# Rescheduling of the event plan around the hand-over from attention to the FFN, and of the router, output and bias events across FFN tiles

A Trainium2 kernel in raw Bass, reviewed for correctness before it was run.

## The reference

~~~python
import numpy as np
import jax
import jax.numpy as jnp
def _softmax(x, axis=-1):
    return jax.nn.softmax(x, axis=axis)
def _gelu(x):
    return jax.nn.gelu(x, approximate=True)
def _silu(x):
    return jax.nn.silu(x)
def _sigmoid(x):
    return jax.nn.sigmoid(x)
def _layernorm(x, axis=-1, eps=1e-05):
    m = jnp.mean(x, axis=axis, keepdims=True)
    v = jnp.var(x, axis=axis, keepdims=True)
    return (x - m) / jnp.sqrt(v + eps)
def _scatter_add(tgt, idx, src, axis=0):
    return tgt.at[idx].add(src)
def _segment_sum(src, seg, n):
    return jax.ops.segment_sum(src, seg, n)
kernel_name = 'mk_adaln_d1_jaxref_r8_e7967e'
def setup_inputs(seed: int=0):
    np.random.seed(seed)
    _w = jnp.asarray
    def _L0_attn_setup():
        import jax, jax.numpy as jnp
        import numpy as np
        key = jax.random.key(seed)
        ks = jax.random.split(key, 5)
        B, S, D = (1, 512, 256)
        H, Dh = (16, 128)
        scale = 1.0 / np.sqrt(D).astype(np.float32)
        return {'x': jax.random.normal(ks[0], (B, S, D), dtype=jnp.float32), 'W_K': jax.random.normal(ks[1], (H, Dh, D), dtype=jnp.float32) * scale, 'W_Q': jax.random.normal(ks[2], (H, Dh, D), dtype=jnp.float32) * scale, 'W_V': jax.random.normal(ks[3], (H, Dh, D), dtype=jnp.float32) * scale, 'W_O': jax.random.normal(ks[4], (D, H * Dh), dtype=jnp.float32) * scale}
    _L0_attn_in = _L0_attn_setup()
    def _L0_ffn_setup():
        import jax, jax.numpy as jnp
        import numpy as np
        COST_LAMBDA = 1e-07
        HID = [128, 256, 384, 512, 128, 256, 384, 512]
        TOP_K = 2
        def _gelu(v):
            return jax.nn.gelu(v, approximate=False)
        def _forward(x, down_w, down_b, up_w, up_b, router_w, router_b, shared_w1, shared_b1, shared_w2, shared_b2, core_w, core_b, expert_params):
            E = len(expert_params)
            h = x @ down_w + down_b
            cost = jnp.array([w1.shape[0] * w1.shape[1] + w2.shape[0] * w2.shape[1] for w1, _, w2, _ in expert_params], jnp.float32)
            logits = x @ router_w + router_b - COST_LAMBDA * cost
            probs = jax.nn.softmax(logits, axis=-1)
            topv, topi = jax.lax.top_k(probs, TOP_K)
            gate = jax.nn.softmax(topv, axis=-1)
            out = jnp.zeros_like(h)
            for k in range(TOP_K):
                mask = jax.nn.one_hot(topi[..., k], E, dtype=h.dtype)
                acc = jnp.zeros_like(h)
                for e, (w1, b1, w2, b2) in enumerate(expert_params):
                    hm = h * mask[..., e:e + 1]
                    acc = acc + (_gelu(_gelu(hm) @ w1 + b1) @ w2 + b2)
                out = out + acc * gate[..., k:k + 1]
            out = out + 0.1 * (_gelu(_gelu(h) @ shared_w1 + shared_b1) @ shared_w2 + shared_b2)
            out = out @ up_w + up_b
            out = out + (_gelu(x) @ core_w + core_b)
            return out
        key = jax.random.key(seed)
        ks = iter(jax.random.split(key, 80))
        def W(shape):
            return jax.random.normal(next(ks), shape, jnp.float32) * 0.02
        B, T, D, L = (4, 256, 256, 128)
        inp = {'x': jax.random.normal(next(ks), (B, T, D), jnp.float32)}
        inp['down_w'] = W((D, L))
        inp['down_b'] = jnp.zeros((L,), jnp.float32)
        inp['up_w'] = W((L, D))
        inp['up_b'] = jnp.zeros((D,), jnp.float32)
        inp['router_w'] = W((D, len(HID)))
        inp['router_b'] = jnp.zeros((len(HID),), jnp.float32)
        inp['shared_w1'] = W((L, L))
        inp['shared_b1'] = jnp.zeros((L,), jnp.float32)
        inp['shared_w2'] = W((L, L))
        inp['shared_b2'] = jnp.zeros((L,), jnp.float32)
        inp['core_w'] = W((D, D))
        inp['core_b'] = jnp.zeros((D,), jnp.float32)
        for e, h in enumerate(HID):
            inp[f'e{e}_w1'] = W((L, h))
            inp[f'e{e}_b1'] = jnp.zeros((h,), jnp.float32)
            inp[f'e{e}_w2'] = W((h, L))
            inp[f'e{e}_b2'] = jnp.zeros((L,), jnp.float32)
        return inp
    _L0_ffn_in = _L0_ffn_setup()
    _L0_c = _w((lambda *s: np.random.randn(*s).astype(np.float32) * 0.05)(4, 256))
    _L0_wmod = _w((lambda *s: np.random.randn(*s).astype(np.float32) * 0.05)(256, 6 * 256) * 256 ** (-0.5))
    _d = {'L0_attn_x': _L0_attn_in['x'], 'L0_attn_W_K': _L0_attn_in['W_K'], 'L0_attn_W_Q': _L0_attn_in['W_Q'], 'L0_attn_W_V': _L0_attn_in['W_V'], 'L0_attn_W_O': _L0_attn_in['W_O'], 'L0_ffn_down_w': _L0_ffn_in['down_w'], 'L0_ffn_down_b': _L0_ffn_in['down_b'], 'L0_ffn_up_w': _L0_ffn_in['up_w'], 'L0_ffn_up_b': _L0_ffn_in['up_b'], 'L0_ffn_router_w': _L0_ffn_in['router_w'], 'L0_ffn_router_b': _L0_ffn_in['router_b'], 'L0_ffn_shared_w1': _L0_ffn_in['shared_w1'], 'L0_ffn_shared_b1': _L0_ffn_in['shared_b1'], 'L0_ffn_shared_w2': _L0_ffn_in['shared_w2'], 'L0_ffn_shared_b2': _L0_ffn_in['shared_b2'], 'L0_ffn_core_w': _L0_ffn_in['core_w'], 'L0_ffn_core_b': _L0_ffn_in['core_b'], 'L0_ffn_e0_w1': _L0_ffn_in['e0_w1'], 'L0_ffn_e0_b1': _L0_ffn_in['e0_b1'], 'L0_ffn_e0_w2': _L0_ffn_in['e0_w2'], 'L0_ffn_e0_b2': _L0_ffn_in['e0_b2'], 'L0_ffn_e1_w1': _L0_ffn_in['e1_w1'], 'L0_ffn_e1_b1': _L0_ffn_in['e1_b1'], 'L0_ffn_e1_w2': _L0_ffn_in['e1_w2'], 'L0_ffn_e1_b2': _L0_ffn_in['e1_b2'], 'L0_ffn_e2_w1': _L0_ffn_in['e2_w1'], 'L0_ffn_e2_b1': _L0_ffn_in['e2_b1'], 'L0_ffn_e2_w2': _L0_ffn_in['e2_w2'], 'L0_ffn_e2_b2': _L0_ffn_in['e2_b2'], 'L0_ffn_e3_w1': _L0_ffn_in['e3_w1'], 'L0_ffn_e3_b1': _L0_ffn_in['e3_b1'], 'L0_ffn_e3_w2': _L0_ffn_in['e3_w2'], 'L0_ffn_e3_b2': _L0_ffn_in['e3_b2'], 'L0_ffn_e4_w1': _L0_ffn_in['e4_w1'], 'L0_ffn_e4_b1': _L0_ffn_in['e4_b1'], 'L0_ffn_e4_w2': _L0_ffn_in['e4_w2'], 'L0_ffn_e4_b2': _L0_ffn_in['e4_b2'], 'L0_ffn_e5_w1': _L0_ffn_in['e5_w1'], 'L0_ffn_e5_b1': _L0_ffn_in['e5_b1'], 'L0_ffn_e5_w2': _L0_ffn_in['e5_w2'], 'L0_ffn_e5_b2': _L0_ffn_in['e5_b2'], 'L0_ffn_e6_w1': _L0_ffn_in['e6_w1'], 'L0_ffn_e6_b1': _L0_ffn_in['e6_b1'], 'L0_ffn_e6_w2': _L0_ffn_in['e6_w2'], 'L0_ffn_e6_b2': _L0_ffn_in['e6_b2'], 'L0_ffn_e7_w1': _L0_ffn_in['e7_w1'], 'L0_ffn_e7_b1': _L0_ffn_in['e7_b1'], 'L0_ffn_e7_w2': _L0_ffn_in['e7_w2'], 'L0_ffn_e7_b2': _L0_ffn_in['e7_b2'], 'L0_c': _L0_c, 'L0_wmod': _L0_wmod}
    _x0 = _d['L0_attn_x']
    _d['L0_attn_x'] = jax.random.normal(jax.random.fold_in(jax.random.key(seed), 1), (4, 512, 256), dtype=_x0.dtype)
    del _x0
    return _d
def reference(L0_attn_x, L0_attn_W_K, L0_attn_W_Q, L0_attn_W_V, L0_attn_W_O, L0_ffn_down_w, L0_ffn_down_b, L0_ffn_up_w, L0_ffn_up_b, L0_ffn_router_w, L0_ffn_router_b, L0_ffn_shared_w1, L0_ffn_shared_b1, L0_ffn_shared_w2, L0_ffn_shared_b2, L0_ffn_core_w, L0_ffn_core_b, L0_ffn_e0_w1, L0_ffn_e0_b1, L0_ffn_e0_w2, L0_ffn_e0_b2, L0_ffn_e1_w1, L0_ffn_e1_b1, L0_ffn_e1_w2, L0_ffn_e1_b2, L0_ffn_e2_w1, L0_ffn_e2_b1, L0_ffn_e2_w2, L0_ffn_e2_b2, L0_ffn_e3_w1, L0_ffn_e3_b1, L0_ffn_e3_w2, L0_ffn_e3_b2, L0_ffn_e4_w1, L0_ffn_e4_b1, L0_ffn_e4_w2, L0_ffn_e4_b2, L0_ffn_e5_w1, L0_ffn_e5_b1, L0_ffn_e5_w2, L0_ffn_e5_b2, L0_ffn_e6_w1, L0_ffn_e6_b1, L0_ffn_e6_w2, L0_ffn_e6_b2, L0_ffn_e7_w1, L0_ffn_e7_b1, L0_ffn_e7_w2, L0_ffn_e7_b2, L0_c, L0_wmod):
    def _L0_attn_ref(x, W_K, W_Q, W_V, W_O):
        import jax, jax.numpy as jnp
        import numpy as np
        b, pos, d_model = x.shape
        d_head = W_K.shape[1]
        k = jnp.einsum('ihd,bpd->biph', W_K, x)
        q = jnp.einsum('ihd,bpd->biph', W_Q, x)
        v = jnp.einsum('ihd,bpd->biph', W_V, x)
        scores = jnp.einsum('biph,biqh->biqp', k, q)
        mask = jnp.tril(jnp.ones((pos, pos), dtype=x.dtype))
        masked = scores * mask - jnp.float32(10000000000.0) * (1.0 - mask)
        attn = jax.nn.softmax(masked / jnp.sqrt(jnp.float32(d_head)), axis=-1)
        z = jnp.einsum('biqp,biph->biqh', attn, v)
        z_flat = jnp.transpose(z, (0, 2, 1, 3)).reshape(b, pos, -1)
        out = jnp.einsum('df,bqf->bqd', W_O, z_flat)
        return out
    def _L0_ffn_ref(x, down_w, down_b, up_w, up_b, router_w, router_b, shared_w1, shared_b1, shared_w2, shared_b2, core_w, core_b, e0_w1, e0_b1, e0_w2, e0_b2, e1_w1, e1_b1, e1_w2, e1_b2, e2_w1, e2_b1, e2_w2, e2_b2, e3_w1, e3_b1, e3_w2, e3_b2, e4_w1, e4_b1, e4_w2, e4_b2, e5_w1, e5_b1, e5_w2, e5_b2, e6_w1, e6_b1, e6_w2, e6_b2, e7_w1, e7_b1, e7_w2, e7_b2):
        import jax, jax.numpy as jnp
        import numpy as np
        COST_LAMBDA = 1e-07
        HID = [128, 256, 384, 512, 128, 256, 384, 512]
        TOP_K = 2
        def _gelu(v):
            return jax.nn.gelu(v, approximate=False)
        def _forward(x, down_w, down_b, up_w, up_b, router_w, router_b, shared_w1, shared_b1, shared_w2, shared_b2, core_w, core_b, expert_params):
            E = len(expert_params)
            h = x @ down_w + down_b
            cost = jnp.array([w1.shape[0] * w1.shape[1] + w2.shape[0] * w2.shape[1] for w1, _, w2, _ in expert_params], jnp.float32)
            logits = x @ router_w + router_b - COST_LAMBDA * cost
            probs = jax.nn.softmax(logits, axis=-1)
            topv, topi = jax.lax.top_k(probs, TOP_K)
            gate = jax.nn.softmax(topv, axis=-1)
            out = jnp.zeros_like(h)
            for k in range(TOP_K):
                mask = jax.nn.one_hot(topi[..., k], E, dtype=h.dtype)
                acc = jnp.zeros_like(h)
                for e, (w1, b1, w2, b2) in enumerate(expert_params):
                    hm = h * mask[..., e:e + 1]
                    acc = acc + (_gelu(_gelu(hm) @ w1 + b1) @ w2 + b2)
                out = out + acc * gate[..., k:k + 1]
            out = out + 0.1 * (_gelu(_gelu(h) @ shared_w1 + shared_b1) @ shared_w2 + shared_b2)
            out = out @ up_w + up_b
            out = out + (_gelu(x) @ core_w + core_b)
            return out
        ep = [(e0_w1, e0_b1, e0_w2, e0_b2), (e1_w1, e1_b1, e1_w2, e1_b2), (e2_w1, e2_b1, e2_w2, e2_b2), (e3_w1, e3_b1, e3_w2, e3_b2), (e4_w1, e4_b1, e4_w2, e4_b2), (e5_w1, e5_b1, e5_w2, e5_b2), (e6_w1, e6_b1, e6_w2, e6_b2), (e7_w1, e7_b1, e7_w2, e7_b2)]
        return _forward(x, down_w, down_b, up_w, up_b, router_w, router_b, shared_w1, shared_b1, shared_w2, shared_b2, core_w, core_b, ep)
    x = L0_attn_x
    mod = (_silu(L0_c) @ L0_wmod).reshape(L0_c.shape[0], 6, 1, -1)
    sa, ca, ga, sb, cb, gb = (mod[:, 0], mod[:, 1], mod[:, 2], mod[:, 3], mod[:, 4], mod[:, 5])
    ga = (2 * (ga >= 0) - 1) * jnp.maximum(jnp.abs(ga), 0.25)
    gb = (2 * (gb >= 0) - 1) * jnp.maximum(jnp.abs(gb), 0.25)
    h = _layernorm(x, axis=-1) * (1 + ca) + sa
    x = x + ga * _L0_attn_ref(h, L0_attn_W_K, L0_attn_W_Q, L0_attn_W_V, L0_attn_W_O)
    h = _layernorm(x, axis=-1) * (1 + cb) + sb
    x = x + gb * _L0_ffn_ref(h, L0_ffn_down_w, L0_ffn_down_b, L0_ffn_up_w, L0_ffn_up_b, L0_ffn_router_w, L0_ffn_router_b, L0_ffn_shared_w1, L0_ffn_shared_b1, L0_ffn_shared_w2, L0_ffn_shared_b2, L0_ffn_core_w, L0_ffn_core_b, L0_ffn_e0_w1, L0_ffn_e0_b1, L0_ffn_e0_w2, L0_ffn_e0_b2, L0_ffn_e1_w1, L0_ffn_e1_b1, L0_ffn_e1_w2, L0_ffn_e1_b2, L0_ffn_e2_w1, L0_ffn_e2_b1, L0_ffn_e2_w2, L0_ffn_e2_b2, L0_ffn_e3_w1, L0_ffn_e3_b1, L0_ffn_e3_w2, L0_ffn_e3_b2, L0_ffn_e4_w1, L0_ffn_e4_b1, L0_ffn_e4_w2, L0_ffn_e4_b2, L0_ffn_e5_w1, L0_ffn_e5_b1, L0_ffn_e5_w2, L0_ffn_e5_b2, L0_ffn_e6_w1, L0_ffn_e6_b1, L0_ffn_e6_w2, L0_ffn_e6_b2, L0_ffn_e7_w1, L0_ffn_e7_b1, L0_ffn_e7_w2, L0_ffn_e7_b2)
    return x
_drawn_inputs = setup_inputs
def setup_inputs(seed=0):
    import zlib
    import numpy as np
    out = dict(_drawn_inputs(seed))
    spreads = {'L0_ffn_down_b': (0.0, 0.8),
     'L0_ffn_up_b': (0.0, 0.337),
     'L0_ffn_router_b': (0.0, 0.8),
     'L0_ffn_shared_b1': (0.0, 0.8),
     'L0_ffn_shared_b2': (0.0, 0.8),
     'L0_ffn_core_b': (0.0, 0.311),
     'L0_ffn_e0_b1': (0.0, 0.8),
     'L0_ffn_e0_b2': (0.0, 0.8),
     'L0_ffn_e1_b1': (0.0, 0.8),
     'L0_ffn_e1_b2': (0.0, 0.8),
     'L0_ffn_e2_b1': (0.0, 0.8),
     'L0_ffn_e2_b2': (0.0, 0.8),
     'L0_ffn_e3_b1': (0.0, 0.8),
     'L0_ffn_e3_b2': (0.0, 0.8),
     'L0_ffn_e4_b1': (0.0, 0.8),
     'L0_ffn_e4_b2': (0.0, 0.8),
     'L0_ffn_e5_b1': (0.0, 0.8),
     'L0_ffn_e5_b2': (0.0, 0.8),
     'L0_ffn_e6_b1': (0.0, 0.8),
     'L0_ffn_e6_b2': (0.0, 0.8),
     'L0_ffn_e7_b1': (0.0, 0.8),
     'L0_ffn_e7_b2': (0.0, 0.8)}
    factors = {'L0_ffn_down_w': 8.0,
     'L0_ffn_up_w': 3.494,
     'L0_ffn_router_w': 8.0,
     'L0_ffn_shared_w1': 8.0,
     'L0_ffn_shared_w2': 8.0,
     'L0_ffn_e0_w1': 8.0,
     'L0_ffn_e0_w2': 8.0,
     'L0_ffn_e1_w1': 8.0,
     'L0_ffn_e1_w2': 8.0,
     'L0_ffn_e2_w1': 8.0,
     'L0_ffn_e2_w2': 8.0,
     'L0_ffn_e3_w1': 8.0,
     'L0_ffn_e3_w2': 8.0,
     'L0_ffn_e4_w1': 8.0,
     'L0_ffn_e4_w2': 8.0,
     'L0_ffn_e5_w1': 8.0,
     'L0_ffn_e5_w2': 8.0,
     'L0_ffn_e6_w1': 8.0,
     'L0_ffn_e6_w2': 8.0,
     'L0_ffn_e7_w1': 8.0,
     'L0_ffn_e7_w2': 8.0}
    for name, (base, spread) in spreads.items():
        noise = np.random.default_rng([zlib.crc32(name.encode()), seed]).standard_normal(out[name].shape)
        drawn = base * np.exp(spread * noise) if base else spread * noise
        out[name] = jnp.asarray(drawn.astype(out[name].dtype))
    for name, factor in factors.items():
        out[name] = (out[name] * factor).astype(out[name].dtype)
    return out
~~~

## The kernel before

This version passed the check below.

Parts that the change does not touch are left out, as marked.

~~~python
from contextlib import ExitStack
import concourse.bass as bass
from concourse import mybir
F32 = mybir.dt.float32
F32R = mybir.dt.float32r
U32 = mybir.dt.uint32
ALU = mybir.AluOpType
ACT = mybir.ActivationFunctionType
AX = mybir.AxisListType
B, S, D, H, DH = 4, 512, 256, 16, 128
NU = B * H
NG = 4
HID = [128, 256, 384, 512, 128, 256, 384, 512]
NC = sum(HID) // 128
ORDER = [3, 2, 0, 1, 4, 5, 6, 7]
PLACE = [n for n, e in enumerate(ORDER) for _ in range(HID[e] // 128)]
LAG = 4
FIRST_ACC = 6
EULER = 2.718281828459045
WARM = 60, 16, 12
INV = 1.0 / float(DH) ** 0.5
BIG = 3.0e38
F_W1, F_DOWN, F_CORE, F_SH1, F_SH2, F_UP, F_RT = 0, 2560, 2816, 3328, 3456, 3584, 3840
F_END = 3856
W2_END = NC * 128
C_ID, C_MASK, C_EXM, C_IOTA, C_COST, C_RB, C_ONE, C_END = 0, 128, 640, 800, 808, 816, 824, 832
B_DOWN, B_SH1, B_B1, B_SH2, B_END = 0, 1, 2, 22, 23
P_OFF = [0, 128, 384, 768]
S_AT = [(1, 0), (2, 256), (1, 128), (0, 0)]
S_ORDER = [(1, [0, 2]), (0, [3]), (2, [1])]
T_BLK = [(0, 4), (4, 3), (8, 2), (7, 1)]
def unit(u):
    return u // 16, (u % 16) // 4, u % 4
def attention_plan():
# ... lines 35 to 39 left out
    for b in (1, 2, 3):
        i = (0, 2, 5)[b - 1]
        if b == 1:
            put(pre, i, ("h", b, 0))
            put(post, i, ("h", b, 1))
            continue
        fill[i] = [[("st", b, 0)], [("st", b, 1)], [("st", b, 2)], [("st", b, 3)]]
        fill[i + 1] = [[("nm", b, 0)], [("nm", b, 1)]]
        put(post, i + 1, ("h", b, 0))
        put(post, i + 2, ("h", b, 1))
    for n in range(4, 16):
        put(pre, 16 * (n // 4 - 1) + 5 + 2 * (n % 4), ("wh", n))
    for n in range(16, 20):
        put(pre, 34 + n, ("wh", n))
    for b in range(2):
        fill[54 + 4 * b] = [[("st", B + b, k)] for k in range(4)]
        fill[55 + 4 * b] = [[("nm", B + b, 0)], [("nm", B + b, 1)]]
        put(post, 55 + 4 * b, ("h2", b, 0))
        put(post, 56 + 4 * b, ("h2", b, 1))
    put(post, 60, ("wh", 20))
    plan = [("mod0",)] + [("st", 0, k) for k in range(4)] + [
        ("silu",), ("nb", 0), ("nm", 0, 0), ("nm", 0, 1), ("mod",), ("wh", 0), ("ld", 2),
        ("h", 0, 0), ("h", 0, 1), ("wh", 1), ("ld", 3),
        ("q", 0), ("st", 1, 0), ("st", 1, 1), ("k", 0), ("wh", 2), ("ld", 4), ("S", 0), ("st", 1, 2), ("st", 1, 3),
        ("q", 1), ("ri", 0), ("k", 1), ("norm", 0), ("nb", 1), ("ty", 0), ("nm", 1, 0), ("nm", 1, 1), ("v", 0, 0),
        ("mg",), ("tr", 0), ("S", 1), ("q", 2), ("ri", 1), ("k", 2), ("norm", 1), ("ty", 1), ("pt", 0), ("mh",), ("v", 0, 1),
        ("wh", 3), ("tr", 1)]
    loads = {0: [5]}
    for i, events in pre.items():
        for ev in events:
            if ev[0] == "wh":
                loads.setdefault(i + 1, []).append(ev[1] + 2)
    for i in range(NU - 3):
        steps = list(fill.get(i, []))
        def add(*events):
            for ev in events:
                plan.append(ev)
                if steps and ev[0] in ("S", "q", "wo", "z", "v"):
                    plan.extend(steps.pop(0))
        add(("S", i + 2), ("q", i + 3), ("ri", i + 2), ("k", i + 3), ("norm", i + 2))
        if i >= 2:
            add(("wo", i // 2 - 1, i % 2))
        add(("ty", i + 2), ("v", i // 2 + 1, i % 2), ("pt", i + 1))
        add(*pre.get(i, []))
        add(("z", i), ("tr", i + 2))
        plan += [("ld", n) for n in loads.get(i, [])]
        plan += [ev for group in steps for ev in group]
        plan += post.get(i, [])
    u = NU - 1
    plan += [("S", u), ("wo", u // 2 - 2, 1), ("v", u // 2, 1), ("ex", u), ("ri", u), ("r", 0), ("rs", 0, 1),
             ("rs", 0, 2), ("pt", u - 1), ("ra",), ("wx", u // 2 - 2, 1), ("b1",)] + [("rs", 0, k) for k in range(3, 10)] + [
             ("dn", 0), ("z", u - 2)]
    return plan + [("norm", u), ("ty", u), ("tr", u), ("z", u - 1), ("ld", 22)]
def ffn_plan():
    last = NU // 2 - 1
    at = {}
    def put(t, j, *events):
        at.setdefault((t, j), []).extend(events)
    def router(b, steps, weights):
        first, exps, rest = steps
        put(*first, ("r", b))
        put(first[0], first[1] + 1, ("rs", b, 1), ("rs", b, 2))
        for c in range(4):
            put(exps[0], exps[1] + c, ("rp", b, c))
        for k, j in enumerate(rest[1], 3):
            put(rest[0], j, ("rs", b, k))
        put(*weights, ("wt", b))
    put(0, 0, ("rs", 0, 10), ("rs", 0, 11), ("rs", 0, 12))
    put(0, 1, ("wo", last - 1, 0), ("rs", 0, 13), ("rs", 0, 14))
    put(0, 2, ("wo", last - 1, 1), ("wh", 21))
    put(0, 3, ("pt", NU - 1), ("wt", 0), ("wl", 0), ("wl", 1), ("wl", 2))
    put(0, 4, ("wh", 22))
    router(1, ((0, 5), (0, 7), (0, (11, 11, 11, 12, 12, 14, 14, 16, 16, 16, 17, 17))), (0, 19))
    put(0, 6, ("z", NU - 1))
    put(0, 7, ("st", 6, 0), ("st", 6, 1))
    put(0, 8, ("wo", last, 0), ("st", 6, 2), ("st", 6, 3))
    put(0, 9, ("wo", last, 1), ("wl", 3), ("nb", 6))
    put(0, 10, ("nm", 6, 0))
    put(0, 11, ("nm", 6, 1), ("d0", 0))
    put(0, 12, ("d0", 1))
    put(0, 13, ("dn", 1))
    put(0, 14, ("h2", 2, 0), ("d0", 2))
    put(0, 15, ("h2", 2, 1), ("st", 7, 0))
    put(0, 16, ("st", 7, 1), ("st", 7, 2))
    put(0, 17, ("st", 7, 3), ("dta", 0))
    put(0, 18, ("nb", 7), ("dta", 1))
    put(0, 19, ("nm", 7, 0), ("dta", 2))
    put(0, 20, ("nm", 7, 1))
    put(1, 0, ("dt",))
    put(1, 3, ("h2", 3, 0))
    put(1, 4, ("h2", 3, 1), ("D", 0))
    put(1, 5, ("hs", 0, 0))
    put(1, 7, ("gx", 0, 0), ("hs", 0, 1))
    put(1, 9, ("gx", 0, 1))
    late = 14, 14, 14, 15, 15, 16, 16, 18, 18, 18, 19, 19
    router(2, ((1, 5), (1, 8), (1, late)), (2, 0))
    router(3, ((2, 4), (2, 5), (2, late)), (3, 0))
    for t in range(1, B):
        first = t == 1
        put(t, 0, ("xb", t - 1))
        put(t, 3, ("D", t))
        put(t, 6, ("o", t - 1))
        put(t, 11 if first else 7, ("up", t - 1, 0))
        put(t, 12 if first else 8, ("up", t - 1, 1))
        put(t, 12 if first else 9, ("hs", t, 0))
        put(t, 14 if first else 11, ("gx", t, 0), ("hs", t, 1))
        put(t, 17 if first else 14, ("gx", t, 1))
        if t + 1 < B:
            put(t, 17, ("dn", t + 1))
    put(B - 1, 16, ("xb", B - 1))
    chunks = B * (NC + 1)
    plan, later = [], []
    for n in range(chunks + LAG + 1):
        m = n - LAG
        if 0 <= m < chunks and EXP_OF(m) != EXP_OF(m + 1) and EXP_OF(m) != (0, 1) or m == FIRST_ACC:
            t, e = EXP_OF(m) if m != FIRST_ACC else (0, 1)
            plan.append(("acc", t, e))
            if e and 8 * t + e + 3 < 8 * B:
                later.append(8 * t + e + 3)
        while later and ("wt", later[0] // 8) in plan and ("wl", 3) in plan:
            plan.append(("wl", later.pop(0)))
        if n < chunks:
            plan.append(("w1", n))
        if LAG <= n < chunks + LAG:
            plan.append(("w2", m))
        plan += at.get(divmod(n, NC + 1), [])
    plan += [("ug", B - 1, 0), ("ug", B - 1, 1), ("o", B - 1), ("up", B - 1, 0), ("up", B - 1, 1)]
    return plan
def EXP_OF(n):
    t, j = divmod(n, NC + 1)
    return t, (0 if j == 0 else 1 + PLACE[j - 1])
MISC = {"h": True, "q": True, "k": True, "v": True, "z": True, "wo": False, "h2": True, "r": False,
        "dn": True, "up": False, "wt": False, "D": False, "mg": False, "ms": False, "dt": False}
BY_V = (0, 1, 21, 22)
ACT_NM = ((0, 1), (1, 0), (1, 1), (6, 0), (6, 1), (7, 0), (7, 1))
NB_AT = {0: 1, 1: 2, 6: 3, 7: 4}
OWN = [("acc", B - 1, 8)]
def build(nc, x, ct, wmod, wat, wfa, wfb, cst, bcol, b2, ub, cb, out, scr, scw):
    attention = attention_plan()
    plan = attention + ffn_plan()
    use, rd, last_of, bank_no, used_before = {}, {}, {}, {}, {}
    for n, ev in enumerate(plan):
        if ev[0] in MISC:
            use[ev] = len(use)
            free = range(5 if n < len(attention) else 2)
            bank_no[ev] = min(free, key=lambda k: use[last_of[k]] if k in last_of else -1)
            used_before[ev] = last_of.get(bank_no[ev])
            last_of[bank_no[ev]] = ev
            if MISC[ev[0]]:
                rd[ev] = len(rd)
    accs = [ev for ev in plan if ev[0] in ("acc",)]
    acc_no = {ev[1:]: n for n, ev in enumerate(accs)}
    last_chunk = {}
# ... lines 193 to 196 left out
    with ExitStack() as ctx:
        def sb(name, cols, dt=F32, parts=128):
            return ctx.enter_context(nc.sbuf_tensor(name, [parts, cols], dt))
        def sem(name):
            return ctx.enter_context(nc.semaphore(name))
        hh, hl = sb("hh", 4096, F32R), sb("hl", 4096, F32R)
        W = [sb("W0", 8192, F32R), sb("W1", 8192, F32R)]
        X = sb("X", 4096)
# ... lines 205 to 214 left out
        mv = sb("mv", 8 + 24)
        rs = sb("rs", 16)
        sm = sb("sm", 4)
        nb = sb("nb", 4)
        ri = sb("ri", 4)
        wg = sb("wg", 128)
        rt = sb("rt", 256)
# ... lines 222 to 224 left out
        sb("spare", 8)
        Dz = sb("Dz", 128, mybir.dt.bfloat16)
        Dm = sb("Dm", 128, F32R, parts=96)
        g0z = sb("g0z", 320, F32R)
        with ExitStack() as att:
            def sa(name, cols, dt=F32):
                return att.enter_context(nc.sbuf_tensor(name, [128, cols], dt))
            qk = sa("qk", 2048, F32R)
            PB = sa("PB", 1280)
# ... lines 234 to 246 left out
        PS = [ctx.enter_context(nc.psum_tensor(f"S{n}", [128, 512], F32)) for n in range(3)]
        PT = [ctx.enter_context(nc.psum_tensor(f"T{n}", [128, 512], F32)) for n in range(2)]
        M = [ctx.enter_context(nc.psum_tensor(f"M{n}", [128, 512], F32)) for n in range(3)]
        HID_AT = PS + M[2:]
# ... lines 251 to 290 left out
        def hTc(b, k, c):
            s = slice(b * 1024 + k * 512 + c * 128, b * 1024 + k * 512 + c * 128 + 128)
            return hh[:, s], hl[:, s]
        def wt(slot, at, n):
            return W[slot][:, at:at + n], W[slot][:, 4096 + at:4096 + at + n]
        def z_half(u, c2):
            e = u % 2
            return 2 * e + c2 if u // 2 % 2 == 0 else e + 2 * c2
        def zs(u):
            if u == NU - 2:
                both = ur[:, 1024:2048].rearrange("p (s a n) -> p s a n", s=2, a=2)
                return both[:, :, 0], both[:, :, 1]
# ... lines 303 to 305 left out
        def zc(u, c2, c):
            if u == NU - 2:
                o = 1024 + c2 * 512 + 128 * c
                return ur[:, o:o + 128], ur[:, o + 256:o + 384]
# ... lines 310 to 339 left out
        def xn_at(ev):
            return stage[:, 0:1024] if ev[:2] in (("h2", 2), ("h2", 3)) else tmp[:]
        def lane(pair, a, n):
            return pair[0][:, a:a + n], pair[1][:, a:a + n]
# ... lines 344 to 353 left out
        def piece_after(n):
            if n < 8:
                return None
            if n < 20:
                return ("wo", 8 * (n // 4) - 9, 1)
            return (("q", NU - 1), ("k", NU - 1), ("v", NU // 2 - 1, 1))[n - 20]
        tmp_read = [use[("h", b, 1)] + 1 for b in range(B)] + [use[("h2", b, 1)] + 1 for b in range(B)]
        block = ctx.enter_context(nc.Block())
        @block.sync
        def _(sp):
# ... lines 364 to 376 left out
            sp.dma_start(X[:, 2048:4096], wmod[:, 1024:3072]).then_inc(s_wm2, 16)
            for ev in plan:
                if ev[0] == "ms":
                    sp.wait_ge(mf, use[ev] + 1)
                    load_x(2)
                    load_x(3)
                elif ev[0] == "ld":
                    n = ev[1]
                    lo_done(sp, n - 2)
                    load(n)
                elif ev[0] == "wt":
                    t = ev[1]
                    sp.wait_ge(me, use[ev] + 1)
                    sp.dma_start(scw[8 * t:8 * t + 8, :], wF(t)).then_inc(s_ws[t], 16)
                elif ev[0] == "wl":
                    i = ev[1]
                    sp.wait_ge(s_ws[i // 8], 16)
                    if i in (0, 3):
                        sp.wait_ge(me, use[("wo", NU // 2 - 5 + 4 * (i == 3), 1)] + 1)
                    elif i < 3:
                        sp.wait_ge(mf, use[("h2", 1, 1)] + 1)
                    else:
                        sp.wait_ge(s_ac, acc_no[divmod(i - 4, 8)[0], (i - 4) % 8 + 1] + 1)
                    row = i // 8 * 8 + ORDER[i % 8]
                    sp.dma_start(wb_at(i), scw[row:row + 1, :].broadcast_to([128, 512])).then_inc(s_wb[i % 4], 16)
                elif ev[0] == "tr":
# ... lines 403 to 406 left out
                    for b in range(4):
                        src = Yt[32 * b:32 * b + 32, :].rearrange("p (c n) -> p c n", c=4)
                        sp.dma_start(ptl[u % 2][:, 320 * b:320 * b + 320].bitcast(F32), src).then_inc(s_pt[u % 2], 16)
                elif ev == ("z", NU - 1):
                    sp.wait_ge(s_gd, 32)
                    sp.wait_ge(s_pt[1], 64 * (NU // 2))
                    flat = scr[1].rearrange("(o b) n -> o (b n)", o=1)
                    sp.dma_start(gab[:, 1024:2048], flat.broadcast_to([128, 1024])).then_inc(s_gb, 16)
                elif ev[0] == "up" and (ev[2] == 1 or ev[1] == B - 1):
                    _, t, c = ev
                    sp.wait_ge(s_fin, 2 * t + c + 1)
# ... lines 418 to 421 left out
        def _(pool):
            pool.memset(rs[:, 12:16], -0.5).then_inc(s_mh, 1)
            pool.memset(ebase[:], float(EULER)).then_inc(s_mh, 1)
            pool.dma_start(bc[:], bcol).then_inc(s_bc, 16)
# ... lines 426 to 430 left out
            ln_no = 0
            for ev in plan:
                if ev[0] == "st" and ev[2] == 3:
                    if ln_no == 0:
                        pool.wait_ge(s_mh, 2)
                    pool.wait_ge(s_ve, ln_no + 1)
                    pool.tensor_tensor(rs[:, 4:8], rs[:, 0:4], rs[:, 12:16], ALU.pow).then_inc(s_r0, 1)
                    ln_no += 1
                if ev[0] == "mg":
# ... lines 440 to 456 left out
                if ev[0] == "acc" and ev[2] > 0 and ev not in OWN:
# ... lines 458 to 461 left out
                    pool.tensor_tensor(acc_at(t), acc_at(t), prod[:, (i % 2) * 512:(i % 2) * 512 + 512],
                                       ALU.add).then_inc(s_pa, 1)
                if ev[0] == "rp" or ev[0] == "rs" and ev[2] == 9:
                    pool.wait_ge(s_rt, 15 * ev[1] + (3 if ev[0] == "rp" else 10))
                    if ev[0] == "rp":
# ... lines 467 to 469 left out
                    pool.tensor_tensor(dst, ebase[:, 0:w], src, ALU.pow).then_inc(s_le, 1)
                if ev == ("wh", 1):
                    _, slot, a, w = piece(1)
                    pool.wait_ge(s_st[1], 16)
                    pool.tensor_copy(wt(slot, a, w)[0], stage[:, 1024:2048]).then_inc(s_w1, 1)
                if ev[0] == "wh" and ev[1] not in BY_V:
                    n = ev[1]
                    _, slot, a, w = piece(n)
                    hi, lo = wt(slot, a, w)
                    hi_done(pool, n)
                    pool.tensor_tensor(lo, stage[:, (n % 2) * 1024:(n % 2) * 1024 + w], hi.bitcast(F32),
                                       ALU.subtract).then_inc(s_wl, 1)
                if ev[0] == "wx" or ev[0] == "wo" and ("wx",) + ev[1:] not in plan:
                    _, p, c2 = ev
                    a = unit(2 * p)[1] * 1024 + c2 * 512
                    pool.wait_ge(me, use[("wo", p, c2)] + 1)
                    if p:
                        pool.wait_ge(s_y, 2 * p + c2 - 1)
                    pool.tensor_tensor(X[:, a:a + 512], X[:, a:a + 512], fb[:, c2 * 512:c2 * 512 + 512],
                                       ALU.add).then_inc(s_y, 1)
                if ev[0] == "pt":
                    u = ev[1]
                    for c in range(0 if u == NU - 2 else 2):
                        s = slice(640 * c, 640 * c + 640)
                        pool.wait_ge(s_ph, 2 * u + c + 1)
                        pool.tensor_tensor(ptl[u % 2][:, s], ptl[u % 2][:, s].bitcast(F32),
                                           pth[u % 2][:, s].bitcast(F32), ALU.subtract).then_inc(s_pl, 1)
                if ev[0] == "hs":
                    _, t, k = ev
                    pool.wait_ge(me, use[("h2", t, 1)] + 1)
                    pool.wait_ge(mf, use[("h2", 3, 1)] + 1)
                    a, l = hT(t, k)
                    pool.wait_ge(s_xg, 2 * t + k)
                    pool.tensor_tensor(stage[:, 0:512], a.bitcast(F32), l.bitcast(F32), ALU.add).then_inc(s_hs, 1)
                if ev[0] == "xb":
# ... lines 505 to 514 left out
                    pool.tensor_tensor(y, y, gg.broadcast_to([128, 4, 256]), ALU.add).then_inc(s_xb, 1)
                if ev[0] == "up" and ev[1] < B - 1:
                    _, t, c = ev
                    y = X[:, t * 1024 + c * 512:t * 1024 + c * 512 + 512]
# ... lines 519 to 522 left out
        def _(act):
            act.dma_start(sil[:, 0:8], ct).then_inc(s_ct, 16)
            def exps(u, ns):
                for n in ns:
# ... lines 527 to 530 left out
                    for i in chunks:
                        w = 128 * (i + 1)
                        a = S_AT[i][1]
                        ins = act.activation(PB[:, P_OFF[i]:P_OFF[i] + w], PS[bk][:, a:a + w], ACT.Exp,
                                             bias=nb[:, i:i + 1], scale=-1.0, accum_out=sm[:, i:i + 1])
                    ins.then_inc(s_E, 1)
            for ev in plan:
                kind = ev[0]
                if kind == "mod0":
                    act.wait_ge(s_ct, 16)
                    act.activation(sil[:, 8:16], sil[:, 0:8], ACT.Exp, scale=-1.0).then_inc(s_sil, 1)
                elif kind == "b1":
                    act.wait_ge(s_bc, 16)
                    act.activation(g0[:, 0:20], bc[:, B_B1:B_B1 + 20], ACT.Gelu).then_inc(s_g0, 1)
                elif kind == "wh" and ev[1] != 1:
                    n = ev[1]
                    _, slot, a, w = piece(n)
                    act.wait_ge(s_st[n % 2], 16 * (n // 2 + 1))
                    if piece_after(n):
                        act.wait_ge(mf, use[piece_after(n)] + 1)
                    act.copy(wt(slot, a, w)[0], stage[:, (n % 2) * 1024:(n % 2) * 1024 + w]).then_inc(s_wh, 1)
                elif kind == "nm" and ev[1:] in ACT_NM:
                    _, n, k = ev
                    b = n % B
# ... lines 555 to 560 left out
                    for c in (2 * k, 2 * k + 1):
                        s = slice(b * 1024 + 256 * c, b * 1024 + 256 * c + 256)
                        ins = act.activation(dst[:, 256 * c:256 * c + 256], X[:, s], ACT.Identity,
                                             bias=rs[:, 8 + c:9 + c], scale=rs[:, 4 + c:5 + c])
                    ins.then_inc(s_xn, 1)
                elif kind in ("h", "h2"):
                    _, b, k = ev
                    o = 0 if kind == "h" else 16
# ... lines 569 to 575 left out
                elif kind == "norm":
                    u = ev[1]
                    act.wait_ge(s_ri, u + 1)
                    for i in (1, 0, 2, 3):
                        p = PB[:, P_OFF[i]:P_OFF[i] + 128 * (i + 1)]
                        act.activation(p, p, ACT.Copy, scale=ri[:, i:i + 1]).then_inc(s_P3, 1)
                elif kind in ("q", "k", "v", "z"):
                    act.wait_ge(mf, use[ev] + 1)
# ... lines 584 to 594 left out
                    if kind == "q" and ev[1] >= 2:
                        exps(ev[1] - 1, [1, 2])
                elif kind == "ex" or kind == "S" and ev[1] < NU - 1:
                    u = ev[1]
                    exps(u, [0] if 1 <= u < NU - 1 else [0, 1, 2])
                elif kind == "ra":
                    act.wait_ge(s_rt, 3)
                    act.activation(rt[:, 64:96], rt[:, 32:64], ACT.Exp).then_inc(s_ra, 1)
                elif kind == "pt":
                    u = ev[1]
                    act.wait_ge(s_pt[u % 2], 64 * (u // 2 + 1))
                    for c in range(2):
                        s = slice(640 * c, 640 * c + 640)
                        act.copy(pth[u % 2][:, s], ptl[u % 2][:, s].bitcast(F32)).then_inc(s_ph, 1)
                elif kind == "dn":
                    t = ev[1]
                    act.wait_ge(mf, use[ev] + 1)
                    if t:
                        act.wait_ge(me, use[("dn", t - 1)] + 1)
                    act.activation(u_at(t)[0], bank(ev)[:], ACT.Gelu,
                                   bias=bc[:, B_DOWN:B_DOWN + 1]).then_inc(mh, 1)
                    act.activation(bank(ev)[:], bank(ev)[:], ACT.Gelu,
                                   bias=bc[:, B_DOWN:B_DOWN + 1]).then_inc(s_v, 1)
                elif kind == "gx":
                    _, t, k = ev
                    act.wait_ge(s_xl, 2 * t + k)
                    if t >= 2:
                        act.wait_ge(mf, use[("up", t - 2, 1)] + 1)
                    act.wait_ge(s_hs, 2 * t + k + 1)
                    act.activation(stage[:, 512:1024], stage[:, 0:512], ACT.Gelu).then_inc(s_v, 1)
                    act.activation(gx_at(t, k)[0], stage[:, 0:512], ACT.Gelu).then_inc(s_xg, 1)
                elif kind == "w1":
# ... lines 627 to 629 left out
                    if n == 3:
                        act.wait_ge(s_ty, NU)
                    act.wait_ge(s_f1, n + 1)
                    act.activation(Gs(n)[0], HID_AT[n % 4][:], ACT.Gelu, bias=bias).then_inc(s_gh, 1)
                    act.activation(HID_AT[n % 4][:], HID_AT[n % 4][:], ACT.Gelu, bias=bias).then_inc(s_v, 1)
        @block.tensor
        def _(pe):
# ... lines 637 to 646 left out
            for ev in plan:
                kind = ev[0]
                if kind in MISC:
                    m = use[ev]
                    o = bank(ev)
                    if used_before[ev] and kind != "dt":
                        pe.wait_ge(me, use[used_before[ev]] + 1)
                if kind == "mod":
# ... lines 655 to 670 left out
                elif kind == "ms":
# ... lines 672 to 675 left out
                    ins.then_inc(mf, 1)
                elif kind in ("h", "h2"):
                    _, b, k = ev
                    if k == 0:
# ... lines 680 to 689 left out
                elif kind in ("q", "k"):
# ... lines 691 to 696 left out
                    for k in range(2):
                        if k and h == 0:
                            pe.wait_ge(me, use[("h", b, 1)] + 1)
                        ins = mm3(o[:], wt(g % 2, a + 512 * k, 128), hT(b, k), k == 0, k == 1)
                    ins.then_inc(mf, 1)
                elif kind == "v":
# ... lines 703 to 705 left out
                    for c in range(2):
                        for k in range(2):
                            ins = mm3(o[:, 256 * c:256 * c + 256], hTc(b, k, 2 * c2 + c),
                                      wt(g % 2, 2048 + 512 * k + 128 * h, 256), k == 0, k == 1)
                    ins.then_inc(mf, 1)
                elif kind == "S":
# ... lines 712 to 724 left out
                elif kind == "z":
# ... lines 726 to 728 left out
                    va = (u // 2 % 2) * 1024 + (u % 2) * 128
                    if u == NU - 2:
                        pe.wait_ge(s_pv, 2)
                    else:
                        pe.wait_ge(s_pl, 2 * u + 2 - 2 * (u > NU - 2))
                    for j in range(4):
                        ins = mm3(o[:, 128 * j:512], (vh[:, va + 256 * j:va + 256 * j + 128],
                                                      vl[:, va + 256 * j:va + 256 * j + 128]),
                                  (pt_block(pth[u % 2], j), pt_block(ptl[u % 2], j)), j == 0, j == 3)
                    ins.then_inc(mf, 1)
                elif kind == "wo":
                    _, p, c2 = ev
                    g = unit(2 * p)[0]
                    pe.wait_ge(me, use[("z", 2 * p + 1)] + 1)
                    lo_done(pe, 4 * g + 3)
                    for c in range(2):
                        for n in range(2):
                            h = (2 * p + n) % 4
                            ins = mm3(o[:, 256 * c:256 * c + 256], zc(2 * p + n, c2, c),
                                      wt(g % 2, 3072 + 256 * h, 256), n == 0, n == 1)
                    ins.then_inc(mf, 1)
                elif kind == "r":
                    b = ev[1]
                    lo_done(pe, 19)
                    pe.wait_ge(me, use[("h2", b, 1)] + 1)
                    both = W[0][:].rearrange("p (a n) -> p a n", a=2)
                    for c in range(4):
# ... lines 756 to 760 left out
                    ins.then_inc(mf, 1)
                elif kind == "dn":
                    t = ev[1]
                    lo_done(pe, 19)
                    pe.wait_ge(me, use[("h2", t, 1)] + 1)
                    for k in range(2):
                        ins = mm3(o[:], wt(0, F_DOWN + 128 * k, 128), hT(t, k), k == 0, k == 1)
                    ins.then_inc(mf, 1)
                elif kind == "w1":
                    n = ev[1]
                    t, j = divmod(n, NC + 1)
                    if j == 0:
                        pe.wait_ge(me, use[("dn", t)] + 1)
                    if n >= 4:
                        pe.wait_ge(s_gl, n - 3)
                    elif n == 3:
                        pe.wait_ge(me, use[last_of[2]] + 1)
                    else:
                        pe.wait_ge(s_E, 3 * NU)
                    a = F_SH1 if j == 0 else F_W1 + 128 * (j - 1)
                    mm3(HID_AT[n % 4][:], wt(0, a, 128), u_at(t), True, True).then_inc(s_f1, 1)
                elif kind == "w2":
                    n = ev[1]
                    t, j = divmod(n, NC + 1)
                    X_ = acc_no[EXP_OF(n)]
                    first, last = first_chunk[EXP_OF(n)] == n, last_chunk[EXP_OF(n)] == n
                    pe.wait_ge(s_gl, n + 1)
                    if t == 0 and j and (j - 1) % 8 == 0:
                        lo_done(pe, 20 + (j - 1) // 8)
                    if first:
                        pe.wait_ge(s_ac, X_ - 1) if X_ >= 2 else pe.wait_ge(me, use[last_of[3 + X_]] + 1)
                    w = wt(0, F_SH2, 128) if j == 0 else wt(1, 128 * (j - 1), 128)
                    ins = mm3(PT[X_ % 2][:], w, Gs(n), first, last)
                    if last:
                        ins.then_inc(s_o, 1)
                elif kind == "dta":
                    o = bank(("dt",))
                    if ev[1] == 0:
                        lo_done(pe, 22)
                        pe.wait_ge(s_gz, 1)
                        pe.wait_ge(me, use[used_before[("dt",)]] + 1)
                    for c in range(7 * ev[1], min(NC, 7 * ev[1] + 7)):
                        both = W[1][:].rearrange("p (a n) -> p a n", a=2)[:, :, 128 * c:128 * c + 128]
                        ins = pe.matmul(o[0:16, 0:256].rearrange("p (a n) -> p a n", a=2), g0z[:, 16 * c:16 * c + 16], both,
                                        start=(c == 0), stop=(c == NC - 1))
                    if ev[1] == 2:
                        ins.then_inc(s_dt, 1)
                elif kind == "dt":
                    pe.wait_ge(s_dc, 1)
                    pe.matmul(o[0:8, 256:384], cc[0:48, C_ONE:C_ONE + 8], bx[:], start=True, stop=True).then_inc(mf, 1)
                elif kind == "wt":
                    t = ev[1]
                    pe.wait_ge(s_rt, 15 * t + 15)
# ... lines 814 to 817 left out
                elif kind == "D":
                    t = ev[1]
                    pe.wait_ge(me, use[("wt", t)] + 1)
                    pe.wait_ge(me, use[("dt",)] + 1)
                    pe.matmul(o[:], Dm[:], wT(t), start=True, stop=True).then_inc(mf, 1)
                elif kind == "ug":
                    _, t, c2 = ev
                    o = bank(("up", t, c2))
                    pe.wait_ge(me, use[used_before[("up", t, c2)]] + 1)
                    pe.wait_ge(s_xl, 2 * t + 2)
                    for c in range(2):
                        cx = 2 * c2 + c
                        for k in range(2):
                            mm3(o[:, 256 * c:256 * c + 256], lane(gx_at(t, k), 128 * cx, 128),
                                wt(0, F_CORE + 256 * k, 256), c == 0 and k == 0, False)
                elif kind == "up":
                    _, t, c2 = ev
                    pe.wait_ge(s_xl, 2 * t + 2)
                    for c in range(2):
                        cx = 2 * c2 + c
                        oo = o[:, 256 * c:256 * c + 256]
                        for k in range(2 if t < B - 1 else 0):
                            mm3(oo, lane(gx_at(t, k), 128 * cx, 128), wt(0, F_CORE + 256 * k, 256), k == 0, False)
                        pe.wait_ge(s_oc, t + 1 + (c2 if t == B - 1 else 0))
                        ins = mm3(oo, lane((oh, ol), 128 * cx, 128), wt(0, F_UP, 256), False, c == 1 or t < B - 1)
                    ins.then_inc(mf, 1)
        @block.vector
        def _(v):
            chain = [0]
            s_l = ctx.enter_context(nc.semaphore("s_l"))
# ... lines 848 to 853 left out
            def per(ap):
                return bcast(ap.rearrange("p (a n) -> p a n", n=1), [128, 4, 8])
            def router(ev, b, k):
                L, e0, pr = rt[:, 0:32], rt[:, 32:64], rt[:, 64:96]
                L3, e3, pr3 = (a.rearrange("p (a n) -> p a n", a=4) for a in (L, e0, pr))
# ... lines 859 to 911 left out
                if b:
                    v.wait_ge(mf, use[("wt", b - 1)] + 1)
                link(v.tensor_copy(o4[:, :, 0:2, 0:8], w4.broadcast_to([128, 4, 2, 8])))
                return v.tensor_tensor(o4[:, :, 2:3, 0:8], w4, o4[:, :, 0:1, 0:8].bitcast(F32), ALU.subtract)
# ... lines 916 to 921 left out
            xv = 0
            for ev in plan:
                kind = ev[0]
                if kind == "mod0":
# ... lines 926 to 937 left out
                elif kind == "ms":
                    v.wait_ge(mf, use[ev] + 1)
                    v.tensor_copy(modt[:, 16:24], bank(ev)[:, 0:8])
                    v.tensor_scalar(modt[:, 24:32], bank(ev)[:, 8:16], 1.0, None, ALU.add).then_inc(me, 1)
                elif kind == "wh" and ev[1] in BY_V:
                    n = ev[1]
                    _, slot, a, w = piece(n)
                    hi, lo = wt(slot, a, w)
                    hi_done(v, n)
                    v.tensor_tensor(lo, stage[:, (n % 2) * 1024:(n % 2) * 1024 + w], hi.bitcast(F32), ALU.subtract)\
                     .then_inc(s_wd, 1)
                elif kind == "silu":
                    silu()
                elif kind == "st":
                    _, n, k = ev
                    b = n % B
# ... lines 954 to 971 left out
                    else:
                        v.wait_ge(s_st_, 3 * n + 3)
                        v.tensor_scalar(rs[:, 0:4], mv[:, 1:8:2], 1e-5, None, ALU.add).then_inc(s_ve, 1)
                elif kind == "nb":
                    n = ev[1]
                    v.wait_ge(s_r0, n + 1)
                    v.scalar_tensor_tensor(out=rs[:, 8:12], in0=mv[:, 0:8:2], scalar=-1.0, in1=rs[:, 4:8],
                                           op0=ALU.mult, op1=ALU.mult).then_inc(s_nb, 1)
                elif kind == "nm" and ev[1:] not in ACT_NM:
                    _, n, k = ev
                    b = n % B
# ... lines 983 to 986 left out
                    for c in (2 * k, 2 * k + 1):
                        ins = v.tensor_scalar(dst[:, 256 * c:256 * c + 256],
                                              X[:, b * 1024 + 256 * c:b * 1024 + 256 * c + 256],
                                              mv[:, 2 * c:2 * c + 1], rs[:, 4 + c:5 + c], ALU.subtract, ALU.mult)
                    ins.then_inc(s_xn, 1)
                elif kind in ("h", "h2"):
# ... lines 993 to 1026 left out
                elif kind == "ri":
                    u = ev[1]
                    v.wait_ge(s_E, 3 * u + 3)
                    if u:
                        v.wait_ge(s_P3, 4 * u)
                    v.reciprocal(ri[:], sm[:]).then_inc(s_ri, 1)
                elif kind == "ty":
                    u = ev[1]
# ... lines 1035 to 1042 left out
                elif ev == ("pt", NU - 2):
                    for c in range(2):
                        s = slice(640 * c, 640 * c + 640)
                        v.wait_ge(s_ph, 2 * NU - 3 + c)
                        v.tensor_tensor(ptl[0][:, s], ptl[0][:, s].bitcast(F32), pth[0][:, s].bitcast(F32),
                                        ALU.subtract).then_inc(s_pv, 1)
# ... lines 1049 to 1062 left out
                elif kind in ("r", "rs"):
# ... lines 1064 to 1068 left out
                    if k:
                        v.wait_ge(s_rt, 15 * b + k)
                    router(ev, b, k).then_inc(s_rt, 1)
                elif kind == "d0":
                    k = ev[1]
                    gz = g0[:, 20:180].rearrange("p (a n) -> p a n", n=8)
                    z3 = g0z[:].rearrange("p (a n) -> p a n", n=16)
                    if k == 0:
                        v.wait_ge(s_g0, 1)
                        a = g0[:, 0:20].rearrange("p (a n) -> p a n", n=1)
                        ex = cc[:, C_EXM:C_EXM + 160].rearrange("p (a n) -> p a n", n=8)
                        v.tensor_tensor(gz, ex, bcast(a, [128, 20, 8]), ALU.mult).then_inc(s_d0, 1)
                    elif k == 1:
                        v.wait_ge(s_d0, 1)
# ... lines 1083 to 1098 left out
                elif kind == "wt":
                    v.wait_ge(mf, use[ev] + 1)
                    if ev[1] == 0:
                        v.wait_ge(s_y, 2 * (NU // 2 - 2) + 1)
                    else:
                        v.wait_ge(s_ws[ev[1] - 1], 16)
# ... lines 1105 to 1141 left out
                elif kind == "o" and ev[1] == B - 1:
# ... lines 1143 to 1146 left out
                    v.wait_ge(s_pa, i)
                    v.wait_ge(mf, use[("up", t - 1, 1)] + 1)
                    for c in (0, 256):
                        q, y = prod[:, (i % 2) * 512 + c:(i % 2) * 512 + c + 256], acc_at(t)[:, c:c + 256]
# ... lines 1151 to 1155 left out
                elif kind == "o":
# ... lines 1157 to 1159 left out
                    else:
                        v.wait_ge(s_pa, 8 * t + 8)
                        v.wait_ge(mf, use[("up", t - 1, 1)] + 1)
                    link(v.tensor_copy(oh[:], acc_at(t)))
                    v.tensor_tensor(ol[:], acc_at(t), oh[:].bitcast(F32), ALU.subtract).then_inc(s_oc, 1)
# ... lines 1165 to 1203 left out
def kernel(**inputs):
# ... lines 1205 to 1207 left out
    A = {k: np.asarray(v) for k, v in inputs.items()}
# ... lines 1209 to 1232 left out
    cst[32:48, C_ONE:C_ONE + 8] = np.tile(np.eye(8), (2, 1))
# ... lines 1234 to 1245 left out
    for name, a in ins.items():
        arrays["in_" + name] = np.ascontiguousarray(a)
        aps[name] = nc.dram_tensor("in_" + name, a.shape, F32, kind="ExternalInput").ap()
    out = nc.dram_tensor("out_0", (128, 4096), F32, kind="ExternalOutput").ap()
    scr = nc.dram_tensor("scr", (2, 4, 256), F32, kind="Internal").ap()
    scw = nc.dram_tensor("scw", (8 * B, 512), F32, kind="Internal").ap()
# ... lines 1252 to 1256 left out
~~~

## The change

The change reorders events in the shared plan that every engine walks, without touching any engine's code. One output projection near the end of attention moves later, and its separate Pool step `wx` is dropped. The routers, the bias-table events, the third and fourth `h2`, and the gate weights `wt` move to slots where their engines should be less busy. The aim is to keep TensorE fed across the hand-over and to have the router weights ready earlier.

~~~diff
--- before.py
+++ after.py
@@ -85,11 +85,11 @@
         plan += [("ld", n) for n in loads.get(i, [])]
         plan += [ev for group in steps for ev in group]
         plan += post.get(i, [])
     u = NU - 1
-    plan += [("S", u), ("wo", u // 2 - 2, 1), ("v", u // 2, 1), ("ex", u), ("ri", u), ("r", 0), ("rs", 0, 1),
-             ("rs", 0, 2), ("pt", u - 1), ("ra",), ("wx", u // 2 - 2, 1), ("b1",)] + [("rs", 0, k) for k in range(3, 10)] + [
-             ("dn", 0), ("z", u - 2)]
+    plan += [("S", u), ("v", u // 2, 1), ("ex", u), ("ri", u), ("r", 0), ("rs", 0, 1), ("rs", 0, 2), ("pt", u - 1),
+             ("ra",), ("b1",)] + [("rs", 0, k) for k in range(3, 10)] + [
+             ("dn", 0), ("z", u - 2), ("wo", u // 2 - 2, 1)]
     return plan + [("norm", u), ("ty", u), ("tr", u), ("z", u - 1), ("ld", 22)]
 def ffn_plan():
     last = NU // 2 - 1
     at = {}
@@ -105,44 +105,42 @@
             put(rest[0], j, ("rs", b, k))
         put(*weights, ("wt", b))
     put(0, 0, ("rs", 0, 10), ("rs", 0, 11), ("rs", 0, 12))
     put(0, 1, ("wo", last - 1, 0), ("rs", 0, 13), ("rs", 0, 14))
-    put(0, 2, ("wo", last - 1, 1), ("wh", 21))
-    put(0, 3, ("pt", NU - 1), ("wt", 0), ("wl", 0), ("wl", 1), ("wl", 2))
-    put(0, 4, ("wh", 22))
-    router(1, ((0, 5), (0, 7), (0, (11, 11, 11, 12, 12, 14, 14, 16, 16, 16, 17, 17))), (0, 19))
-    put(0, 6, ("z", NU - 1))
-    put(0, 7, ("st", 6, 0), ("st", 6, 1))
-    put(0, 8, ("wo", last, 0), ("st", 6, 2), ("st", 6, 3))
+    put(0, 2, ("wh", 21))
+    put(0, 3, ("pt", NU - 1))
+    put(0, 4, ("wo", last - 1, 1), ("wh", 22))
+    router(1, ((0, 5), (0, 6), (0, (9, 9, 9, 11, 11, 12, 12, 14, 14, 14, 15, 15))), (0, 19))
+    put(0, 5, ("wt", 0), ("wl", 0), ("wl", 1), ("wl", 2))
+    put(0, 6, ("d0", 0))
+    put(0, 7, ("z", NU - 1), ("st", 6, 0), ("st", 6, 1), ("d0", 1))
+    put(0, 8, ("wo", last, 0), ("st", 6, 2), ("st", 6, 3), ("d0", 2))
     put(0, 9, ("wo", last, 1), ("wl", 3), ("nb", 6))
     put(0, 10, ("nm", 6, 0))
-    put(0, 11, ("nm", 6, 1), ("d0", 0))
-    put(0, 12, ("d0", 1))
-    put(0, 13, ("dn", 1))
-    put(0, 14, ("h2", 2, 0), ("d0", 2))
-    put(0, 15, ("h2", 2, 1), ("st", 7, 0))
-    put(0, 16, ("st", 7, 1), ("st", 7, 2))
-    put(0, 17, ("st", 7, 3), ("dta", 0))
-    put(0, 18, ("nb", 7), ("dta", 1))
-    put(0, 19, ("nm", 7, 0), ("dta", 2))
-    put(0, 20, ("nm", 7, 1))
-    put(1, 0, ("dt",))
-    put(1, 3, ("h2", 3, 0))
-    put(1, 4, ("h2", 3, 1), ("D", 0))
-    put(1, 5, ("hs", 0, 0))
-    put(1, 7, ("gx", 0, 0), ("hs", 0, 1))
-    put(1, 9, ("gx", 0, 1))
-    late = 14, 14, 14, 15, 15, 16, 16, 18, 18, 18, 19, 19
-    router(2, ((1, 5), (1, 8), (1, late)), (2, 0))
-    router(3, ((2, 4), (2, 5), (2, late)), (3, 0))
+    put(0, 11, ("dn", 1), ("nm", 6, 1))
+    put(0, 12, ("h2", 2, 0))
+    put(0, 14, ("h2", 2, 1), ("st", 7, 0))
+    put(0, 15, ("st", 7, 1), ("st", 7, 2))
+    put(0, 16, ("st", 7, 3), ("dta", 0))
+    put(0, 17, ("nb", 7), ("dta", 1))
+    put(0, 18, ("nm", 7, 0), ("dta", 2))
+    put(0, 19, ("nm", 7, 1))
+    put(0, 20, ("dt",))
+    put(1, 0, ("h2", 3, 0))
+    put(1, 3, ("h2", 3, 1))
+    put(1, 4, ("D", 0), ("hs", 0, 0))
+    put(1, 6, ("gx", 0, 0), ("hs", 0, 1))
+    put(1, 8, ("gx", 0, 1))
+    router(2, ((1, 5), (1, 7), (1, (12, 12, 12, 14, 14, 15, 15, 16, 16, 16, 17, 17))), (1, 20))
+    router(3, ((2, 4), (2, 5), (2, (11, 11, 11, 12, 12, 14, 14, 15, 15, 15, 16, 16))), (2, 19))
     for t in range(1, B):
         first = t == 1
         put(t, 0, ("xb", t - 1))
         put(t, 3, ("D", t))
         put(t, 6, ("o", t - 1))
-        put(t, 11 if first else 7, ("up", t - 1, 0))
-        put(t, 12 if first else 8, ("up", t - 1, 1))
-        put(t, 12 if first else 9, ("hs", t, 0))
+        put(t, 11 if first else 8, ("up", t - 1, 0))
+        put(t, 12 if first else 9, ("up", t - 1, 1))
+        put(t, 10 if first else 9, ("hs", t, 0))
         put(t, 14 if first else 11, ("gx", t, 0), ("hs", t, 1))
         put(t, 17 if first else 14, ("gx", t, 1))
         if t + 1 < B:
             put(t, 17, ("dn", t + 1))
~~~

## The check

The check is the build for the chip, then a run in the instruction-level simulator with its race detector on. The run must end, and the outputs must be finite and agree with the reference within bounds. The ways it can end:

A. it passes
B. a data race: two accesses to the same memory (SBUF, PSUM or DRAM) that nothing orders, a PSUM bank conflict among them
C. a semaphore race: a wait that different increments can meet, or an increment or clear that is not ordered with a wait and can change what the wait sees
D. deadlock or hang: instructions wait on each other for ever, whether the build finds the cycle, the simulator stops, or the run times out
E. NaN or inf turns up in an output or on the way
F. wrong values: finite, but they differ from the reference by more than the check allows
G. a read of memory that was never written or still holds another tile's data, or an access out of bounds
H. the build refuses the kernel: no space, an operand or instruction that the hardware rules do not allow, or a check of the builder such as low-precision accumulation
I. the chip stops the program with an error

## The review, before the run

The engines share one plan order. `mf` counts TensorE's completions and `me` counts the evacuations, both indexed by `use[ev]`, so most waits follow a reorder by themselves. The exposed places are those where order was implied by plan position and no wait names it.

**z slots at the end of attention (least trusted).** With u = 63 the tail was `("wo", 29, 1)` … `("z", 61)`. It is now `("z", u - 2), ("wo", u // 2 - 2, 1)`, that is z(61) and then wo(29,1).

`z_half` gives four slots shared by successive pairs:
- Pair 29 is odd, so slot = e + 2*c2. z(58) holds slots 0 and 2; z(59) holds 1 and 3.
- wo(29,1) therefore reads slots 2 and 3 through `zc(2 * p + n, c2, c)`.
- Pair 30 is even, so slot = 2*e + c2. z(61) has e = 1 and writes slots 2 and 3.

These are exactly the slots that wo(29,1) still needs. In the main loop `("wo", i // 2 - 1, i % 2)` stands before `("z", i)`. The evacuation's `act.wait_ge(mf, use[ev] + 1)` then implies that the older reader has finished, because TensorE completes in order.

After the change that wait is satisfied before wo(29,1) runs. TensorE's waits for wo(29,1) are `use[("z", 59)] + 1`, a weight wait, and the bank's previous user five MISC events back, `("h2", 1, 1)`. None of them covers z(61)'s evacuation. ScalarE's high-part copy of z(61), and VectorE's low part after it, are unordered against the stationary reads of wo(29,1).

Only `NU - 2` = 62 gets its own home in `ur`; 61 does not. A wait on wo(29,1) in the omitted lines 584–594 would rescue this without deadlock. Under the old order such a wait would have been redundant, so it is unlikely to be there.

**Other z reuse.** z(63) writes slots 1 and 3, which wo(30,1) reads. wo(30,1) at (0,4) still precedes z(63) at (0,7). z(62) uses `ur`, so wo(30,0) may follow it.

**Removal of `wx`.** Pool now adds at the `wo` event itself. wo(29,1) still makes `s_y` 60, before wo(30,0) makes it 61. VectorE's `wt` 0 waits for 2*(32-2)+1 = 61, which an earlier event supplies.

**PSUM banks.** Attention uses five banks cyclically and the FFN uses two. `dta` uses the bank of `dt` ahead of that event, so at most one MISC event may lie between them. After h2(2,1) at (0,14) come `dta` at (0,16) to (0,18), `wt` 1 at (0,19) and `dt` at (0,20). `used_before` of `dt` is h2(2,1) and `wt` 1 takes the other bank. Safe.

**Router.** `r` 1 now precedes `wt` 0 inside (0,5). `wt` 0 needs `s_rt` 15, reached at (0,1). Router 1 rewrites `o4` only after `mf` of `wt` 0. Each `rp` follows its `rs` 2: in (0,6) and (2,5) the put order is `rs` first.

**Gate weights.** `wt` 2 at (1,20) follows D(0) at (1,4) and D(1) at (1,3). `wt` 3 at (2,19) follows D(2) at (2,3). The `mf` wait covers reuse of `wT`, and `s_ws` covers the previous DMA's read of `wF`.

**Broadcast weights.** `wl` 0–2 at (0,5) precede acc(0,1) at n = 10. `wl` 3 stays behind wo(31,1). `wl` 8 still first goes out at n = 20.

**stage.** hs(0,0) at (1,4) waits for h2(3,1) at (1,3). hs(1,0) at (1,10) follows gx(0,1) at (1,8). The `s_hs`, `s_xg` and `s_xl` counts still alternate.

**Deadlock.** No wait seems to point forward on its own engine. `dt`, `D`, `o` and `up` all have their producers earlier in the plan.

**Numerics, shapes, build.** No operand, dtype or allocation changes. If the z overlap escaped the detector, b = 2 would get wrong finite values.

A 13%, B 74%, C 1%, D 4%, E 1%, F 5%, G 1%, H 1%, I 0%.

Forecast: B

## The result

The version failed with a data race.

~~~text
RaceCondition: Single-core race (core 0)
WRITE(zt) without proper synchronization with prior op READ(zt) which is PE instruction #3934, but this WRITE is only synchronized with PE instructions through #3932.
Prior Instruction I-8240 :  PE Matmult out=[dt.float32@T1_set:[[512, 128], [1, 256]]] in=[dt.float32r@W1_set+7680:[[8192, 128], [1, 256]], dt.float32r@zt_set+1024:[[2048, 128], [1, 128]]] start_tensor_calc=False stop_tensor_calc=False tile_size=(128, 128) tile_position=(0, 0) 
Current Instruction I-2960 : ACT TensorCopy wait:S[mf]>=329 out=[dt.float32r@zt_set+1024:[[2048, 128], [512, 2], [1, 256]]] in=[dt.float32@T0_set:[[512, 128], [1, 512]]]  update:S[mh]++1
~~~

## The repair

A later version passed the same check. Against the failing version:

~~~diff
--- before.py
+++ after.py
@@ -80,21 +80,21 @@
         if i >= 2:
             add(("wo", i // 2 - 1, i % 2))
         add(("ty", i + 2), ("v", i // 2 + 1, i % 2), ("pt", i + 1))
         add(*pre.get(i, []))
         add(("z", i), ("tr", i + 2))
         plan += [("ld", n) for n in loads.get(i, [])]
         plan += [ev for group in steps for ev in group]
         plan += post.get(i, [])
     u = NU - 1
-    plan += [("S", u), ("v", u // 2, 1), ("ex", u), ("ri", u), ("r", 0), ("rs", 0, 1), ("rs", 0, 2), ("pt", u - 1),
-             ("ra",), ("b1",)] + [("rs", 0, k) for k in range(3, 10)] + [
-             ("dn", 0), ("z", u - 2), ("wo", u // 2 - 2, 1)]
+    plan += [("S", u), ("wo", u // 2 - 2, 1), ("v", u // 2, 1), ("ex", u), ("ri", u), ("r", 0), ("rs", 0, 1),
+             ("rs", 0, 2), ("pt", u - 1), ("ra",), ("wx", u // 2 - 2, 1), ("b1",)] + [("rs", 0, k) for k in range(3, 10)] + [
+             ("dn", 0), ("z", u - 2)]
     return plan + [("norm", u), ("ty", u), ("tr", u), ("z", u - 1), ("ld", 22)]
 def ffn_plan():
     last = NU // 2 - 1
     at = {}
     def put(t, j, *events):
         at.setdefault((t, j), []).extend(events)
     def router(b, steps, weights):
         first, exps, rest = steps
         put(*first, ("r", b))
~~~

## Why

**The fault.** The change moves `("wo", u // 2 - 2, 1)` from just after `("S", u)` to just after `("z", u - 2)` in the tail of the attention plan. With u = 63, wo(29,1) now follows z(61) instead of preceding it.

**The shared slots.** `z_half` gives `2 * e + c2` for an even pair and `e + 2 * c2` for an odd one. wo(29,1) reads units 58 and 59 at c2 = 1, which are slots 2 and 3. Unit 61 belongs to even pair 30 with e = 1, so its evacuation writes slots 2 and 3 as well. Only unit 62 is sent elsewhere, by `if u == NU - 2:`.

**The lost order.** ScalarE's evacuation waits with `act.wait_ge(mf, use[ev] + 1)`. TensorE raises `mf` once per MISC event, in plan order. In the old order z(61)'s count could be reached only after wo(29,1) had finished. In the new order it is reached before wo(29,1). TensorE also does not wait for z(61)'s evacuation first: it asks for `use[("z", 2 * p + 1)] + 1`, which is z(59).

**The message fits operand by operand.**
- The write starts at `zt_set+1024` with `[512, 2], [1, 256]`. By the layout of the `ur` home, a slot is 512 columns, high half first. The write therefore covers the high halves of slots 2 and 3, the pattern of an even pair with e = 1.
- The read takes 128 columns at `zt_set+1024`, the first high block of slot 2. Its weight operand is at W1 + 7680. Since 7680 - 4096 = 3584 = 3072 + 256*2, this is the low part for h = 2 in an odd group. Unit 58 has h = 2 and group 3.
- The printed plan puts 327 MISC events before z(61): 8 `h`, 192 `q`/`k`/`v`, 61 `z`, 59 `wo`, 4 `h2`, and one each of `r`, `dn` and `mg`. One `ms`, which the engines handle but the printed plan lines do not place, makes 328. The wait is then 329, as reported.
- The write is ordered through PE #3932, while the read is #3934. This fits z(61)'s last matmul followed by the second matmul of wo(29,1), though the body of `mm3` is not shown.

**The repair.** It restores the tail as it was before the change. The line that cures the race is the one that puts `("wo", u // 2 - 2, 1)` back after `("S", u)`, ahead of `("z", u - 2)`. The wait on `mf` then covers the read again. This is a real ordering on the machine and does not merely silence the check.

Restoring `wx` does nothing for this race. In the printed code it only chooses where Pool adds the projection into X. Moving wo(29,1) ahead of z(61) without `wx` should remove this race too (not run).

All the edits to `ffn_plan` stay in the version that passed. The moves of the routers, `d0`, `dta`, `dt`, `h2`, `wt`, `hs`, `up` and wo(30,1) are therefore not the cause, and that run cleared them in that combination.

**Not settled.** The run stopped at this write. It does not show whether the values would have been wrong. It also does not show whether the low-half write, whose code is left out, would have been reported too.

## On a chip

Yes, it can do harm: the architecture page of the Trainium skill says the engines run in parallel and that unsynchronised access to the same memory is a real hazard. If ScalarE's copy lands before the remaining matmuls of wo(29,1) read slots 2 and 3, they multiply unit 61's data in place of that of units 58 and 59, and the output for batch 2 is wrong without an error. How often that happens depends on timing and was not run.

## The review in hindsight

The review was right, and it named the exact pair. The deciding step was to evaluate `z_half` with numbers on both sides of the move: "wo(29,1) therefore reads slots 2 and 3" against "z(61) has e = 1 and writes slots 2 and 3".

It then asked what the existing wait still implied. It saw that `act.wait_ge(mf, use[ev] + 1)` had protected the older reader only because that reader came earlier in TensorE's order. It closed the other route by listing TensorE's own waits for wo(29,1), including the bank's previous user, `("h2", 1, 1)`. Counting back from wo(29,1) over z(61), `dn`, `r` and `v` confirms that one.

It stated openly that a wait in the omitted lines could rescue the order. The message shows that none did: the copy carries `wait:S[mf]>=329` and is ordered with TensorE only through #3932. Its check of the neighbouring case, wo(30,1) before z(63), and its clearance of the FFN moves agree with the repaired version, which keeps them and passes.

## What to carry to other kernels

When events are reordered in a plan that several engines walk, list each buffer that is reused in rotation and compute the slot of every reader and writer that changed sides. By itself, a wait on a running count protects an earlier reader on the counting engine only while that reader stands before the counted event there. If the reader moves behind it, the wait's text and number can look right and yet no longer cover the read. Check special homes such as the one for unit 62 as well, since a neighbouring unit may not have one.
